# A change to a kernel

A Trainium2 kernel in raw Bass. Each change is traced through the code before it is run; then its result is given, and at the end why.

## The inputs

From the reference program:

~~~python
kernel_name = 'mk_adaln_d2_jaxref_r8_f47d68'
~~~

The reference program's inputs, by name, type and shape:

~~~text
L0_attn_x: float32 [8, 512, 128]
L0_attn_w_in: float32 [256, 128]
L0_attn_b_in: float32 [256]
L0_attn_w_out: float32 [128, 128]
L0_attn_b_out: float32 [128]
L0_attn_m_in_w: float32 [512, 128]
L0_attn_conv_w: float32 [256, 1, 4]
L0_attn_conv_b: float32 [256]
L0_attn_xproj_w: float32 [40, 256]
L0_attn_dt_w: float32 [256, 8]
L0_attn_dt_b: float32 [256]
L0_attn_A_log: float32 [256, 16]
L0_attn_Dp: float32 [256]
L0_attn_m_out_w: float32 [128, 256]
L0_ffn_wg: float32 [128, 8]
L0_ffn_W1: float32 [8, 128, 512]
L0_ffn_b1: float32 [8, 512]
L0_ffn_W2: float32 [8, 512, 128]
L0_ffn_b2: float32 [8, 128]
L0_c: float32 [8, 128]
L0_wmod: float32 [128, 768]
L1_attn_W_qkv: float32 [384, 128]
L1_attn_W_o: float32 [128, 128]
L1_ffn_router_weight: float32 [16, 128]
L1_ffn_e_bias: float32 [16]
L1_ffn_gate_w: float32 [16, 64, 128]
L1_ffn_up_w: float32 [16, 64, 128]
L1_ffn_down_w: float32 [16, 128, 64]
L1_ffn_sh_gate_w: float32 [128, 128]
L1_ffn_sh_up_w: float32 [128, 128]
L1_ffn_sh_down_w: float32 [128, 128]
L1_c: float32 [8, 128]
L1_wmod: float32 [128, 768]
~~~

## The kernel

This version passes the check below. Parts that the changes do not touch are left out, as marked.

~~~python
from contextlib import ExitStack
import concourse.bass as bass
from concourse import mybir
F32 = mybir.dt.float32
BF16 = mybir.dt.bfloat16
U32 = mybir.dt.uint32
ALU = mybir.AluOpType
ACT = mybir.ActivationFunctionType
AX = mybir.AxisListType
ds = bass.ds
P = 128
B = 8
T = 512
N = B * T
NT = N // P
NCH = 2
NS = 16
# ... lines 18 to 22 left out
UNITS = 2 * B
HP = P // 2
PAIRS_S = NS // 2
# ... lines 26 to 32 left out
    at, out = 0, {}
# ... lines 34 to 37 left out
OFF1, WIDTH1 = offsets(PACK1)
E0, F0 = 8, 512
CAP = int(N / E0 * 1.25) + 1
SLOTS = E0 * CAP
SLOT_TILES = -(-SLOTS // P)
ROWS = 112
RT = -(-CAP // ROWS)
# ... lines 45 to 59 left out
def layernorm_stage(nc, tag, W, xT, hT, scale, shift, prefetch=None, before=None):
    center = W[:, OFF1["center"][0]:OFF1["center"][1]]
    mean = W[:, OFF1["mean"][0]:OFF1["mean"][0] + 1]
    eps = W[:, OFF1["eps"][0]:OFF1["eps"][1]]
    ident = W[:, OFF1["ident"][0]:OFF1["ident"][1]]
    with ExitStack() as ctx:
        sem = lambda name: ctx.enter_context(nc.semaphore(f"{tag}_{name}"))
        sb = lambda name, w: ctx.enter_context(nc.sbuf_tensor(f"{tag}_{name}", [P, w], F32))
        ps = lambda name, w: [ctx.enter_context(nc.psum_tensor(f"{tag}_{name}{i}", [P, w], F32)) for i in range(2)]
# ... lines 69 to 77 left out
        with nc.Block() as block:
            if prefetch:
                @block.sync
                def _(sp):
# ... lines 82 to 84 left out
            def _(pe):
# ... lines 86 to 114 left out
            def _(act):
                for n in range(B + 4):
# ... lines 117 to 125 left out
                    if 0 <= b < B:
                        act.wait_ge(var_ready, b + 1)
                        nc.scalar.activation(four(sd, b), var[b % 2][:, :], ACT.Sqrt, bias=eps).then_inc(sd_ready, 1)
# ... lines 129 to 133 left out
            def _(dve):
# ... lines 135 to 151 left out
            if before:
                @block.gpsimd
                def _(pool):
                    before.pool(pool)
def dt_weights(W):
    at = OFF1["wmod0"][0] + NCH * T
    return W[:, at:at + NCH * NCH * P].rearrange("p (c m) -> p c m", c=NCH)
def mamba_stage(nc, x, pack1, W, xT, mod, identb, XP, convW, diagD, negA, sel, fold, nsel, c_rows, slots, y_tok):
    w = lambda name: W[:, OFF1[name][0]:OFF1[name][1]]
    with ExitStack() as ctx:
        sb = lambda name, shape, dt=F32: ctx.enter_context(nc.sbuf_tensor(name, shape, dt))
        ps = lambda name, n=1: ctx.enter_context(nc.psum_tensor(name, [P, n * T], F32))
        sem = lambda name: ctx.enter_context(nc.semaphore(name))
        pre = sb("pre", [P, 4 * T])
        UZ = [sb(f"UZ{i}", [P, 4 * T]) for i in range(2)]
        xd = W[0:2 * NS, OFF1["conv_w"][0]:OFF1["conv_w"][0] + T]
# ... lines 168 to 173 left out
        DU = [sb(f"DU{i}", [P, GRP, T]) for i in range(2)]
# ... lines 175 to 184 left out
        B_ready, Y_done, pp_ready, pp_copied, silu_done, softplus_step, dA_ready = (
            sem("B_ready"), sem("Y_done"), sem("pp_ready"), sem("pp_copied"), sem("silu_done"), sem("softplus_step"), sem("dA_ready"))
# ... lines 187 to 189 left out
        c_stored, c_loaded = sem("c_stored"), [sem("c_loaded0"), sem("c_loaded1")]
        dt_loaded, du_loaded = sem("dt_loaded"), sem("du_loaded")
        xtok, xn = (t[:, :, :].rearrange("p a (k d) -> p (a k) d", d=P) for t in (HS, PRS))
        small = DU[1][:, :, :].rearrange("p g t -> p (g t)")
        silu_c = small[:, 0:2 * B]
        gsign, gabs = (small[:, at:at + 4 * B].rearrange("p (l h b) -> p l h b", l=2, h=2) for at in (2 * B, 6 * B))
        mean, ssq, sd, rs = (small[:, at:at + NT] for at in range(128, 128 + 4 * NT, NT))
        xprojT = small[0:104, T:T + NCH * P]
# ... lines 198 to 202 left out
        act_made, mps_ready, mod_step = sem("act_made"), sem("mps_ready"), sem("mod_step")
        xps_ready, xT_ready, stat_step, root_step = sem("xps_ready"), sem("xT_ready"), sem("stat_step"), sem("root_step")
        nps_ready, h_ready, hp_ready, hp_done = sem("nps_ready"), sem("h_ready"), sem("hp_ready"), sem("hp_done")
        dtW_step, parts_made = sem("dtW_step"), sem("parts_made")
        y_cleared = sem("y_cleared")
# ... lines 208 to 214 stand in the diff
            if u is None:
                return FIRST.index(k)
            if isinstance(u, int):
                return first_of(u) + [x for x in ORDER if wanted(u, x, u < UNITS - 1)].index(k)
            return EACH * u + BEFORE + ORDER.index(k)
        def first_of(u):
# ... lines 221 to 230 stand in the diff
            if k == "x" and isinstance(u, int) and u >= UNITS - 4:
                return False
            return more and not (k[0] in "cz" and isinstance(u, int) and u >= UNITS - 2)
        def pe_step(pe, k, u, v, pv):
            step = k[:2] if k != "mout" and u is not None else k
            if k[-1] != "b" and (u is not None or used(u, k) >= 1):
                pe.wait_ge(pp_copied, used(u, step))
            if k == "mout":
                pe.wait_ge(fin_done, u + 1)
                for c in range(NCH):
                    last = nc.tensor.matmul(pp[:, :], w("m_out")[:, c * P:(c + 1) * P], chunk(YZ, c), start=c == 0, stop=c == NCH - 1)
            elif k[0] == "c":
                n, of = int(k[1]), v + 1 if u is not None or k.endswith("+") else v
                for tap in {"a": (0, 1), "b": (2, 3)}.get(k[-1], range(KC)):
                    last = nc.tensor.matmul(pp[:, :], convW[:, tap, n * P:(n + 1) * P], XP[:, ds((of + 1) * XW + tap, T)],
                                            start=tap == 0, stop=tap == KC - 1)
                if k.endswith("a"):
                    return
            elif k[0] == "z":
                n, of = int(k[1]), v + 1 if u is not None or k.endswith("+") else v
                last = nc.tensor.matmul(pp[:, :], w("m_in")[:, (2 + n) * P:(3 + n) * P], XP[:, ds((of + 1) * XW + PAD, T)], start=True, stop=True)
            elif k == "x":
                last = nc.tensor.matmul(pp[:, :], w("w_in")[:, (1 - pv) * P:(2 - pv) * P], XP[:, ds((u + 5 + pv) * XW + PAD, T)], start=True, stop=True)
            elif k == "xp":
                for c in range(NCH):
                    last = nc.tensor.matmul(pp[0:104, :], w("xproj")[:, c * 104:(c + 1) * 104], chunk(UZ[pv], c), start=c == 0, stop=c == NCH - 1)
            elif k[0] == "n":
                rows = slice(0, 32) if k == "n1" else slice(32, 64)
                last = nc.tensor.matmul(pp[0:104, :], nsel[rows, :], ST[pv][rows, :], start=False, stop=True, skip_group_check=True)
            else:
                n = int(k[1])
                if n == 0:
                    pe.wait_ge(silu_done, v + 2 if u is not None else 1)
                for c in range(NCH):
                    last = nc.tensor.matmul(pp[:, :], dtW[:, c, n * P:(n + 1) * P], chunk(UZ[pv], c), start=c == 0, stop=c == NCH - 1)
            last.then_inc(pp_ready, 1)
# ... lines 267 to 273 left out
        def pe_turn(pe, u, p, more):
            for j in range(3, NS + 3):
                if j + 2 < NS:
                    pe_spread(pe, 16 * u + j + 2, j + 2, p, False)
                elif more:
# ... lines 279 to 286 stand in the diff
                    pe.wait_ge(fin_done, u + 1)
                    for c in range(NCH):
                        nc.tensor.matmul(chunk(psY, c), diagD[:, c, :], chunk(UZ[p], c), start=True, stop=False)
                pe.wait_ge(prod_ready, 16 * u + n + 5)
                for h in range(2):
# ... lines 292 to 297 stand in the diff
                act.wait_ge(fin_done, u + 1)
                nc.scalar.activation(UZ[pv][:, :], pre[:, :], ACT.Silu).then_inc(silu_done, 1)
                return
            if k == "silu_u":
                act.wait_ge(pp_copied, used(None, "c1") + 1)
                nc.scalar.activation(UZ[0][:, 0:NCH * T], pre[:, 0:NCH * T], ACT.Silu).then_inc(silu_done, 1)
                return
            if k == "silu_z":
                act.wait_ge(pp_copied, used(None, "z1") + 1)
                nc.scalar.activation(UZ[0][:, NCH * T:], pre[:, NCH * T:], ACT.Silu).then_inc(silu_done, 1)
                return
            if k == "exp":
                act.wait_ge(pp_copied, used(u, "d1") + 1)
                nc.scalar.activation(ab[:, :], ab[:, :], ACT.Exp, scale=-1.0).then_inc(softplus_step, 1)
                return
            if k == "ln":
# ... lines 314 to 316 left out
            act.wait_ge(pp_ready, used(u, k) + 1)
            if k == "mout":
                nc.scalar.copy(XP[:, ds(u * XW + PAD, T)], pp[:, ::-1] if pv else pp[:, :]).then_inc(pp_copied, 1)
            elif k[0] == "c":
                n = int(k[1])
                if u is not None or k.endswith("+"):
                    act.wait_ge(silu_done, v + 2)
                nc.scalar.activation(chunk(pre, n), pp[:, :], ACT.Identity, bias=w("conv_b")[:, n:n + 1]).then_inc(pp_copied, 1)
            elif k[0] == "z":
                if u is not None or k.endswith("+"):
                    act.wait_ge(silu_done, v + 2)
                nc.scalar.activation(chunk(pre, 2 + int(k[1])), pp[:, :], ACT.Identity).then_inc(pp_copied, 1)
            elif k == "x":
                nc.scalar.activation(XP[:, ds((u + 5) * XW + PAD, T)], pp[:, :] if pv else pp[:, ::-1], ACT.Identity,
                                     bias=w("b_in")[:, 1 - pv:2 - pv]).then_inc(pp_copied, 1)
            elif k == "xp":
                if u is not None:
                    act.wait_ge(c_stored, 16 * v)
                nc.scalar.copy(ST[pv][0:32, :], pp[0:32, :])
                nc.scalar.copy(xd[:, :], pp[0:2 * NS, :]).then_inc(pp_copied, 1)
            elif k[0] == "n":
                rows = slice(32, 64) if k == "n1" else slice(64, 96)
                nc.scalar.copy(ST[pv][rows, :], pp[rows, :]).then_inc(pp_copied, 1)
            else:
# ... lines 341 to 345 left out
                nc.scalar.activation(chunk(rl, n), pp[:, :], ACT.Relu, bias=w("dt_b")[:, n:n + 1]).then_inc(pp_copied, 1)
# ... lines 347 to 381 left out
        def dve_scan(dve, g, s, u):
            dve.wait_ge(dA_ready, g + 1)
            dve.wait_ge(prod_ready, g + 1)
            if s in ASIDE:
                dve.wait_ge(x_ready, len(ASIDE) * u + ASIDE.index(s) + 1)
# ... lines 387 to 390 left out
            nc.vector.tensor_tensor_scan(H[s % 4][:, :], decay, x, 0.0, ALU.mult, ALU.add).then_inc(scan_done, 1)
        def dve_turn(dve, u, p, more):
# ... lines 393 to 402 left out
            dve.wait_ge(pp_ready, used(u, "mout") + 1)
# ... lines 404 to 421 left out
        def pool_dt(pool, v, pv):
            pool.wait_ge(softplus_step, 2 * v + 2)
            nc.gpsimd.tensor_tensor(rl[:, :], rl[:, :], ab[:, :], ALU.add).then_inc(dtu_ready, 1)
# ... lines 425 to 427 left out
        def pool_turn(pool, u, p, more):
            for j in range(3, NS + 3):
                if j + 2 in ASIDE:
                    pool_aside(pool, j + 2, u, p)
                if j + 2 - NS in ASIDE and more:
                    pool_aside(pool, j + 2 - NS, u + 1, 1 - p)
                if j < NS:
                    pool_state(pool, 16 * u + j, j, u, p)
                elif more:
                    pool_state(pool, 16 * u + j, j - NS, u + 1, 1 - p)
                if j == 7 and more:
                    pool_dt(pool, u + 1, 1 - p)
                if j == 9 and more:
# ... lines 441 to 445 left out
        def load_b(sp, v, i):
# ... lines 447 to 449 left out
            for r in range(2):
                rows = c_rows[ds(v * 2 * NS + r * PAIRS_S + a, b - a + 1), :][0:b - a + 1:b - a, :].unsqueeze(0)
                sp.dma_start(BS[i][r * HP:(r + 1) * HP, :, :], rows.to_broadcast([HP, 2, T])).then_inc(b_loaded[i], 16)
# ... lines 453 to 462 stand in the diff
                    load_b(sp, v, q)
                sp.wait_ge(prod_ready, 16 * v + 4 * q)
                for r in range(2):
                    rows = c_rows[ds(v * 2 * NS + NS + r * PAIRS_S + 2 * q, 2), :].rearrange("i t -> (i t)").unsqueeze(0)
                    sp.dma_start(CS[q % 2][r * HP:(r + 1) * HP, :, :].rearrange("p i t -> p (i t)"),
                                 rows.to_broadcast([HP, 2 * T])).then_inc(c_loaded[q % 2], 16)
        WIDE = SLOT_TILES * ROW
        ZERO_PARTS = -(-WIDE // (GRP * T))
        GROUPS_X = [(0, 1), (1, 4), (4, B)]
        LOADS_X = [(0, 1), (1, 4), (4, 6), (6, B)]
        eps = W[:, OFF1["eps"][0]:OFF1["eps"][1]]
        scales = mod[:, :, :, :].rearrange("p l (h j) b -> p l h j b", h=2)
        half = lambda t, i: t[:, i * T:(i + 1) * T]
        slot = lambda b: XP[:, (2 * b + 2) * XW + PAD:(2 * b + 2) * XW + PAD + T]
        tokens = lambda t, g: t[:, 4 * GROUPS_X[g][0]:4 * GROUPS_X[g][1], :]
        stats = lambda t, g: t[:, 4 * GROUPS_X[g][0]:4 * GROUPS_X[g][1]]
        spread_out = lambda t, g: stats(t, g).unsqueeze(2).to_broadcast([P, 4 * (GROUPS_X[g][1] - GROUPS_X[g][0]), P])
        def pe_x(pe, b):
            for n, (first, _) in enumerate(LOADS_X):
# ... lines 482 to 488 left out
        def pe_mods(pe, first, end):
            for n in range(first, end):
                layer, j = divmod(n, 6)
                last = nc.tensor.matmul((psB if n < 2 else half(X[1], 1))[:, n * B:(n + 1) * B], w(f"wmod{layer}")[:, j * P:(j + 1) * P],
                                        silu_c[:, layer * B:(layer + 1) * B], start=True, stop=True)
            last.then_inc(mps_ready, 1)
        def pe_xn(pe, b):
            pe.wait_ge(stat_step, 6 + 6 * [b < end for _, end in GROUPS_X].index(True))
            if b == 1:
                pe.wait_ge(mod_step, 3)
            if b >= 2:
                pe.wait_ge(h_ready, b - 1)
            for k in range(4):
# ... lines 502 to 509 left out
        def pe_dt(pe, part):
            if part == 0:
                pe.wait_ge(w_loaded[3], 16)
                pe.wait_ge(hp_done, 2)
                for c in range(NCH):
                    last = nc.tensor.transpose(psY[0:104, c * P:(c + 1) * P], w("xproj")[:, c * 104:(c + 1) * 104], w("ident"))
            else:
                pe.wait_ge(dtW_step, 2)
                for c in range(NCH):
                    last = nc.tensor.matmul(psY[:, T + c * NCH * P:T + (c + 1) * NCH * P],
                                            xprojT[96:104, c * P:(c + 1) * P], w("dt_w")[96:104, :], start=True, stop=True)
            last.then_inc(dtW_step, 1)
        def act_square(act, g):
            act.wait_ge(stat_step, 6 * g + 3)
            out = small_sq(g)
            nc.scalar.activation(out, tokens(xn, g).rearrange("p k d -> p (k d)"), ACT.Square).then_inc(root_step, 1)
        def act_deviation(act, g):
            act.wait_ge(stat_step, 6 * g + 4)
            nc.scalar.activation(stats(sd, g), stats(ssq, g), ACT.Sqrt, bias=eps, scale=1.0 / P).then_inc(root_step, 1)
        def act_h(act, b):
            act.wait_ge(nps_ready, b + 1)
            if b == 0:
                act.wait_ge(mod_step, 2)
            nc.scalar.activation(slot(b), half(X[1], b % 2), ACT.Identity, scale=mod[:, 0, 1, b:b + 1], bias=mod[:, 0, 0, b:b + 1]).then_inc(h_ready, 1)
# ... lines 534 to 539 left out
        def act_nsel(act):
            pick = w("pick")
            nc.scalar.mul(nsel[:, 0:32], pick[0:64, :], 0.0)
# ... lines 543 to 549 stand in the diff
            wide = 4 * P * (GROUPS_X[g][1] - GROUPS_X[g][0])
            return DAF[:, 0:wide]
        DAF = DA[:, :, :, :].rearrange("p a c t -> p (a c t)")
        squares = lambda g: small_sq(g).rearrange("p (k d) -> p k d", d=P)
        v = nc.vector
        def dve_xT(dve, b):
            dve.wait_ge(xps_ready, b + 1)
            v.tensor_copy(half(xT, b), half(X[0], b % 2)).then_inc(xT_ready, 1)
        def dve_center(dve, g):
            for n, (first, _) in enumerate(LOADS_X):
                if GROUPS_X[g][0] <= first < GROUPS_X[g][1]:
                    dve.wait_ge(x_loaded[n], 16)
            v.tensor_reduce(stats(mean, g), tokens(xtok, g), AX.X, ALU.add).then_inc(stat_step, 1)
            dve.wait_ge(stat_step, 6 * g + 1)
            v.tensor_scalar(stats(mean, g), stats(mean, g), -1.0 / P, None, ALU.mult).then_inc(stat_step, 1)
            dve.wait_ge(stat_step, 6 * g + 2)
            v.tensor_tensor(tokens(xn, g), tokens(xtok, g), spread_out(mean, g), ALU.add).then_inc(stat_step, 1)
        def dve_squares(dve, g):
            dve.wait_ge(root_step, 2 * g + 1)
            v.tensor_reduce(stats(ssq, g), squares(g), AX.X, ALU.add).then_inc(stat_step, 1)
        def dve_normal(dve, g):
            dve.wait_ge(root_step, 2 * g + 2)
            v.reciprocal(stats(rs, g), stats(sd, g)).then_inc(stat_step, 1)
            dve.wait_ge(stat_step, 6 * g + 5)
            v.tensor_tensor(tokens(xn, g), tokens(xn, g), spread_out(rs, g), ALU.mult).then_inc(stat_step, 1)
        def dve_mods(dve):
            dve.wait_ge(mps_ready, 2)
            v.tensor_copy(mod[:, :, :, :].rearrange("p l j b -> p (l j b)")[:, 2 * B:], half(X[1], 1)[:, 2 * B:12 * B]).then_inc(mod_step, 1)
            dve.wait_ge(mod_step, 3)
            v.tensor_scalar(scales[:, 0, 1, 1, :], scales[:, 0, 1, 1, :], 1.0, None, ALU.add).then_inc(mod_step, 1)
            v.tensor_scalar(scales[:, 1, :, 1, :], scales[:, 1, :, 1, :], 1.0, None, ALU.add).then_inc(mod_step, 1)
            for layer in range(2):
                gate = scales[:, layer, :, 2, :]
                v.tensor_scalar(gsign[:, layer], gate, 0.0, 2.0, ALU.is_ge, ALU.mult).then_inc(mod_step, 1)
                v.scalar_tensor_tensor(gabs[:, layer], gate, -1.0, gate, ALU.mult, ALU.max).then_inc(mod_step, 1)
            dve.wait_ge(mod_step, 9)
            for layer in range(2):
                v.tensor_scalar(gabs[:, layer], gabs[:, layer], 0.25, None, ALU.max).then_inc(mod_step, 1)
            dve.wait_ge(mod_step, 11)
            for layer in range(2):
                v.scalar_tensor_tensor(scales[:, layer, :, 2, :], gsign[:, layer], -1.0, gabs[:, layer], ALU.add, ALU.mult).then_inc(mod_step, 1)
        with nc.Block() as block:
            @block.sync
            def _(sp):
                def load(n, first, last):
                    sp.dma_start(W[:, first:last], pack1[:, first:last]).then_inc(w_loaded[n], 16)
                def load_x(n):
                    part = slice(4 * LOADS_X[n][0], 4 * LOADS_X[n][1])
                    sp.dma_start(xtok[:, part, :], x.rearrange("(n p) d -> p n d", p=P)[:, part, :]).then_inc(x_loaded[n], 16)
                two, w_in, xproj = OFF1["wmod0"][0] + 2 * P, OFF1["w_in"][0], OFF1["xproj"][0]
                sp.dma_start(W[:, 0:P], pack1[:, 0:P]).then_inc(ident_loaded, 16)
# ... lines 601 to 611 stand in the diff
                        sp.dma_start(negA[r * HP:(r + 1) * HP, g * PAIRS_S:(g + 1) * PAIRS_S],
                                     pack1[g % 2 * HP:(g % 2 + 1) * HP, at:at + PAIRS_S]).then_inc(a_loaded, 16)
                sp.wait_ge(parts_made, 1)
                rows = slots[0:SLOT_TILES * P, :].rearrange("(p n) d -> p (n d)", p=P)
                for at in range(0, WIDE, GRP * T):
                    wide = min(GRP * T, WIDE - at)
                    sp.dma_start(rows[:, at:at + wide], zeros[:, 0:wide]).then_inc(zeroed, 16)
# ... lines 619 to 621 left out
                with sp.Fori(0, B - 2) as i:
# ... lines 623 to 628 left out
            def _(pe):
                pe.sem_inc(Y_done, 6)
                pe.wait_ge(ident_loaded, 16)
                pe_x(pe, 0)
                pe.wait_ge(act_made, 1)
# ... lines 634 to 660 left out
                pe.wait_ge(act_made, 2)
# ... lines 662 to 671 left out
                for s in range(5):
                    pe_spread(pe, s, s, 0, True)
                    if s != 1:
                        pe_step(pe, FIRST[9 + max(0, s - 1)], None, 0, 0)
# ... lines 676 to 678 left out
                with pe.Fori(0, B - 2) as i:
# ... lines 680 to 684 left out
                pe.wait_ge(pp_copied, used(UNITS - 1, "mout") + 1)
# ... lines 686 to 690 left out
            def _(act):
                act.wait_ge(w_loaded[0], 16)
                nc.scalar.activation(silu_c, W[:, OFF1["c0"][0]:OFF1["c1"][1]], ACT.Silu).then_inc(act_made, 1)
                nc.scalar.activation(small[:, 2 * T:2 * T + 1], eps, ACT.Sqrt)
                act_square(act, 0)
                act_deviation(act, 0)
                act.wait_ge(ident_loaded, 16)
                nc.scalar.copy(identb[:, :], w("ident"))
                act_nsel(act)
                act_h(act, 0)
                act.wait_ge(w_loaded[2], 16)
# ... lines 702 to 713 stand in the diff
                act_step(act, "d1", None, 0, 0)
                act_step(act, "exp", None, 0, 0)
                act.wait_ge(a_loaded, 128)
                nc.scalar.activation(negA[:, :], negA[:, :], ACT.Exp).then_inc(act_made, 1)
                act.wait_ge(act_made, 3)
                nc.scalar.mul(negA[:, :], negA[:, :], -1.0).then_inc(act_made, 1)
                act_step(act, "ln", None, 0, 0)
                act_h(act, 3)
                act_step(act, "xp", None, 0, 0)
                act_h(act, 4)
                act_step(act, "n1", None, 0, 0)
                act_h(act, 5)
                act_step(act, "n2", None, 0, 0)
                act_h(act, 6)
                act_step(act, "z0", None, 0, 0)
                act_h(act, 7)
                act_step(act, "z1", None, 0, 0)
                act_inputs(act, 1)
                act.wait_ge(act_made, 4)
# ... lines 733 to 739 left out
                with act.Fori(0, B - 2) as i:
# ... lines 741 to 745 left out
                act.wait_ge(pp_ready, used(UNITS - 1, "mout") + 2)
                nc.scalar.copy(XP[:, UNITS * XW + PAD:UNITS * XW + PAD + T], pp[:, ::-1]).then_inc(pp_copied, 1)
            @block.vector
            def _(dve):
                dve_center(dve, 0)
                dve_xT(dve, 0)
                dve.wait_ge(mps_ready, 1)
                v.tensor_copy(mod[:, 0, 0:2, :].rearrange("p j b -> p (j b)"), psB[:, 0:2 * B]).then_inc(mod_step, 1)
                dve.wait_ge(mod_step, 1)
                v.tensor_scalar(mod[:, 0, 1, :], mod[:, 0, 1, :], 1.0, None, ALU.add).then_inc(mod_step, 1)
# ... lines 756 to 776 stand in the diff
                nc.vector.memset(YZ[:, :], 0.0).then_inc(fin_done, 1)
                dve.sem_inc(scan_done, 2)
                dve.wait_ge(fin_done, 1)
# ... lines 780 to 786 left out
                with dve.Fori(0, B - 2) as i:
# ... lines 788 to 793 left out
            def _(pool):
# ... lines 795 to 802 left out
                nc.gpsimd.tensor_copy(sel[:, :, :].rearrange("k (i r) m -> k i r m", r=2), w("pick")[0:96, 0:NS].rearrange("k (r i) -> k i r", r=2).unsqueeze(3).to_broadcast([96, PAIRS_S, 2, HP])).then_inc(parts_made, 1)
                pool.wait_ge(ident_loaded, 16)
                nc.gpsimd.tensor_tensor(fold[:, :], w("ident")[:, 0:HP], w("ident")[:, HP:P], ALU.add).then_inc(parts_made, 1)
# ... lines 806 to 808 left out
                pool.sem_inc(prod_ready, 4)
# ... lines 810 to 821 left out
class MambaOutputs:
    def __init__(self, nc, ctx, W, XP, xT, gate):
        self.nc, self.W, self.XP, self.xT, self.gate = nc, W, XP, xT, gate
        self.ps = [ctx.enter_context(nc.psum_tensor(f"wo_ps{i}", [P, T], F32)) for i in range(2)]
        self.gated = [ctx.enter_context(nc.sbuf_tensor(f"wo_gated{i}", [P, T], F32)) for i in range(2)]
        sem = lambda name: ctx.enter_context(nc.semaphore(name))
# ... lines 828 to 838 left out
    def dve(self, dve, b):
# ... lines 840 to 842 left out
        self.nc.vector.tensor_scalar(self.gated[b % 2][:, :], self.ps[b % 2][:, :], self.W[:, OFF1["b_out"][0]:OFF1["b_out"][1]],
                                     self.gate(b), ALU.add, ALU.mult).then_inc(self.gated_ready, 1)
    def pool(self, pool):
        for b in range(B):
            pool.wait_ge(self.gated_ready, b + 1)
            x = self.xT[:, b * T:(b + 1) * T]
            self.nc.gpsimd.tensor_tensor(x, x, self.gated[b % 2][:, :], ALU.add).then_inc(self.x_ready, 1)
def route_stage(nc, W, W2, hT, slots, cw, W3, pack3):
    w = lambda name: W2[:, OFF2[name][0]:OFF2[name][1]]
    G = NT // GT
    with ExitStack() as ctx:
        sb = lambda name, shape, dt=F32: ctx.enter_context(nc.sbuf_tensor(name, shape, dt))
        sem = lambda name: ctx.enter_context(nc.semaphore(name))
# ... lines 856 to 863 left out
        ps = lambda name, shape: [ctx.enter_context(nc.psum_tensor(f"{name}{i}", shape, F32)) for i in range(2)]
# ... lines 865 to 871 left out
        with nc.Block() as block:
            @block.sync
            def _(sp):
# ... lines 875 to 877 left out
            def _(pe):
# ... lines 879 to 903 left out
            def _(act):
# ... lines 905 to 911 left out
            def _(dve):
# ... lines 913 to 932 left out
                def place(q):
# ... lines 934 to 941 left out
                    v.tensor_tensor(pos[:, :, :], psPN[p][:, 0, :].rearrange("p (t e) -> p t e", e=E0),
                                    tot[:, :, :].rearrange("p e t -> p t e"), ALU.add).then_inc(counted, 1)
# ... lines 944 to 964 left out
            def _(pool):
# ... lines 966 to 974 left out
def experts_stage(nc, W, W2, slots, y_tok, w1, b1, w2):
# ... lines 976 to 978 left out
    with ExitStack() as ctx:
        sb = lambda name, shape, dt=F32: ctx.enter_context(nc.sbuf_tensor(name, shape, dt))
        sem = lambda name: ctx.enter_context(nc.semaphore(name))
# ... lines 982 to 989 left out
        yt = sb("yt", [P, E0 * RT * P])
        tps = [ctx.enter_context(nc.psum_tensor(f"stp{i}", [P, 4, P], F32)) for i in range(2)]
        psH = [ctx.enter_context(nc.psum_tensor(f"psH{i}", [P, HALF], F32)) for i in range(4)]
        psO = [ctx.enter_context(nc.psum_tensor(f"psO{i}", [P, P], F32)) for i in range(2)]
        s_loaded = [sem(f"s_loaded{i}") for i in range(4)]
        w_loaded = [sem(f"ew_loaded{i}") for i in range(2)]
        tps_ready, sT_ready, H_ready, hs_ready, O_ready, yt_ready = (
            sem("stp_ready"), sem("sT_ready"), sem("H_ready"), sem("hs_ready"), sem("O_ready"), sem("yt_ready"))
# ... lines 998 to 1001 left out
        with nc.Block() as block:
            @block.sync
            def _(sp):
                for i in range(4):
                    sp.dma_start(stok[:, cuts[i]:cuts[i + 1], :], src[:, cuts[i]:cuts[i + 1], :]).then_inc(s_loaded[i], 16)
                with sp.Fori(0, E0 // 2) as i:
                    for q in range(2):
                        e = 2 * i + q
                        sp.wait_ge(O_ready, RT * e + RT)
                        sp.dma_start(W1R[q][:, :], w1[ds(e * P, P), :]).then_inc(w_loaded[q], 16)
                        sp.dma_start(B1R[q][:, :], b1[ds(e * P, P), :]).then_inc(w_loaded[q], 16)
                        sp.dma_start(W2R[q][:, :, :], w2[ds(e * F0, F0), :].rearrange("(c p) d -> p c d", p=P)).then_inc(w_loaded[q], 16)
            @block.tensor
            def _(pe):
                pe.sem_inc(O_ready, 2 * RT)
                pe.sem_inc(H_ready, 8)
                for g, tiles in enumerate(groups):
                    if tiles[0] in cuts:
                        pe.wait_ge(s_loaded[cuts.index(tiles[0])], 16)
                    if g >= 2:
                        pe.wait_ge(sT_ready, g - 1)
                    for k, t in enumerate(tiles):
                        if t in cuts:
                            pe.wait_ge(s_loaded[cuts.index(t)], 16)
# ... lines 1026 to 1028 left out
                with pe.Fori(0, E0 // 2) as i:
                    for q in range(2):
                        pe.wait_ge(w_loaded[q], 48 * i + 48)
                        for n, (at, wide) in enumerate(parts):
                            for f in range(NF):
                                k = 16 * i + 8 * q + 4 * n + f
                                pe.wait_ge(hs_ready, k + 1)
                                nc.tensor.matmul(psH[f][:, 0:wide], W1R[q][:, f * P:(f + 1) * P],
                                                 sT[:, ds((2 * i + q) * CAP + at, wide)], start=True, stop=True).then_inc(H_ready, 1)
                    for q in range(2):
                        pe.wait_ge(hs_ready, 16 * i + 8 * q + 12)
                        for r in range(RT):
                            rows = min(ROWS, CAP - r * ROWS)
                            pe.wait_ge(yt_ready, RT * (2 * i + q) + r + 1)
                            for f in range(NF):
                                last = nc.tensor.matmul(psO[r % 2][0:rows, :], hs[q][:, f, r * ROWS:r * ROWS + rows],
                                                        W2R[q][:, f, :], start=f == 0, stop=f == NF - 1)
# ... lines 1046 to 1056 stand in the diff
                        for n, (at, wide) in enumerate(parts):
                            for f in range(NF):
                                act.wait_ge(H_ready, 16 * i + 8 * q + 4 * n + f + 9)
                                nc.scalar.activation(hs[q][:, f, at:at + wide], psH[f][:, 0:wide], ACT.Gelu,
                                                     bias=B1R[q][:, f:f + 1]).then_inc(hs_ready, 1)
            @block.vector
            def _(dve):
# ... lines 1064 to 1068 left out
                dve.wait_ge(ids_loaded, 16 * E0)
# ... lines 1070 to 1073 left out
                spare = w("overflow")[0:ROWS, :]
                v.tensor_tensor(empty[:, 0:NT], empty[:, 0:NT], spare, ALU.mult).then_inc(id_step, 1)
                v.scalar_tensor_tensor(empty[:, NT:], spare[:, 0:E0 * RT - NT], float(N), empty[:, NT:], ALU.add, ALU.mult).then_inc(id_step, 1)
# ... lines 1077 to 1089 stand in the diff
                for e in range(E0):
                    for r in range(RT):
                        rows = min(ROWS, CAP - r * ROWS)
                        pool.wait_ge(yt_ready, RT * e + r + 1 + 2)
                        nc.gpsimd.indirect_dma_start(y_tok, bass.IndirectOffsetOnAxis(ap=row_at[0:rows, RT * e + r:RT * e + r + 1], axis=0),
                                                     yt[0:rows, (RT * e + r) * P:(RT * e + r + 1) * P], None).then_inc(stored, 16)
                pool.wait_ge(stored, 16 * E0 * RT)
def attention_stage(nc, W, W3, tiles, scratch_q, scratch_k, m_scratch, hT, xT, identb, gate, y_tok, cw, moe_gate, scale, shift):
# ... lines 1098 to 1104 left out
    with ExitStack() as ctx:
        sb = lambda name, shape, dt=F32: ctx.enter_context(nc.sbuf_tensor("a_" + name, shape, dt))
        ps = lambda name: ctx.enter_context(nc.psum_tensor("a_" + name, [P, T], F32))
        sem = lambda name: ctx.enter_context(nc.semaphore("a_" + name))
# ... lines 1109 to 1127 left out
        psO, mb = ps("psO"), ps("mb")
# ... lines 1129 to 1180 left out
        def pe_use(pe, name, n, t2, p1):
# ... lines 1182 to 1191 left out
            elif name[0] == "M":
                rows = mb[:, 0:T // 2].bitcast(BF16)
# ... lines 1194 to 1300 left out
        def act_turn(act, c):
            for slot in SLOTS_T:
# ... lines 1303 to 1306 left out
                if slot == 2 and c.more_m:
                    act.wait_ge(mb_ready, 9 if isinstance(c.t, int) and c.t == 0 else v_used(c.t))
                    nc.scalar.copy(HB[:, :], hT[:, ds((c.t + 1) * T, T)]).then_inc(act_copy, 1)
                if slot in PART_SLOTS and c.more_p:
                    act_part(act, c.t + 2, PART_SLOTS[slot])
                if slot % 2 == 0:
# ... lines 1313 to 1318 left out
                    nc.scalar.copy(OT[(slot // 2 - 1) % 2][:, :], psO[:, :]).then_inc(O_copied, 1)
# ... lines 1320 to 1346 left out
        def dve_use(dve, name, n, t, t2, p1):
# ... lines 1348 to 1365 left out
            elif name[0] == "M":
                half = "AB".index(name[1])
                rows = mb[:, 0:T // 2].bitcast(BF16)
                if not isinstance(t, int) or t >= 0:
                    dve.wait_ge(m_loaded[half], 16 * t + 16)
                v.tensor_copy(MTS[half][:, :], rows[0:24, :]).then_inc(mb_used, 1)
            elif name == "F":
                v.tensor_copy(OF[:, :], mb[:, :]).then_inc(mb_used, 1)
            else:
                x = xT[:, ds(t * T, T)]
                v.scalar_tensor_tensor(x, mb[:, :], gate(t), x, ALU.mult, ALU.add).then_inc(mb_used, 1)
# ... lines 1377 to 1388 left out
        def pool_rope(pool, b, x, step, used):
            q = parts[x]
            if step == 0:
                pool.wait_ge(mb_used, used)
                if x or b > 0:
                    pool.wait_ge(part_step, 4 * b + 2 * x)
                nc.gpsimd.tensor_tensor(QR[:, :], TA[:, :], TB[:, :], ALU.add).then_inc(rope_step, 1)
# ... lines 1396 to 1415 left out
        def send_maxima(sp, b, half, used, pb):
            sp.wait_ge(mb_used, used)
            rows = m_scratch[ds(48 * b + 24 * half, 24), :]
            sp.dma_start(rows, MTS[half][:, :]).then_inc(m_stored[half], 16)
            sp.wait_ge(m_stored[half], 16 * b + 16)
            sp.dma_start(qst[pb][MROW:MROW + 3, half * 8 * T:(half + 1) * 8 * T],
                           rows.rearrange("(s h) t -> s (h t)", s=3)).then_inc(m_loaded[half], 16)
# ... lines 1423 to 1425 left out
        eps = W[:, OFF1["eps"][0]:OFF1["eps"][1]]
# ... lines 1427 to 1459 left out
        def act_square(act, b):
            act.wait_ge(copied, b + 1)
            if b >= 2:
                act.wait_ge(var_ready, b - 1)
            nc.scalar.activation(sq[b % 2][:, :], tile(hT, b), ACT.Square).then_inc(sq_ready, 1)
        def act_deviation(act, b):
            act.wait_ge(var_ready, b + 1)
            nc.scalar.activation(four(sd, b), psO[:, 0:4], ACT.Sqrt, bias=eps).then_inc(sd_ready, 1)
# ... lines 1468 to 1470 left out
        def dve_residual(dve, b):
            dve.wait_ge(gps_ready, b + 1)
            nc.vector.scalar_tensor_tensor(tile(xT, b), psS[0][:, :], moe_gate(b), tile(xT, b), ALU.mult, ALU.add).then_inc(x_ready, 1)
# ... lines 1474 to 1491 left out
        def act_lead(act, n):
            if n + 1 < B:
                act_weights(act, n + 1)
            if n - 1 < B:
                act_square(act, n - 1)
            if n - 2 < B:
                act_deviation(act, n - 2)
            act_shift(act, n - 4)
# ... lines 1500 to 1507 left out
        with nc.Block() as block:
            @block.sync
            def _(sp):
# ... lines 1511 to 1533 left out
            def _(pe):
# ... lines 1535 to 1566 left out
                pe.sem_inc(PV_done, 1)
# ... lines 1568 to 1582 left out
            def _(act):
                nc.scalar.activation(warm[:, :], eps, ACT.Sqrt)
# ... lines 1585 to 1587 left out
                act_square(act, 0)
                act_deviation(act, 0)
                act_square(act, 1)
# ... lines 1591 to 1596 left out
                act_deviation(act, 1)
                act_part(act, 0, 0)
                act_square(act, 2)
# ... lines 1600 to 1603 left out
                act_deviation(act, 2)
                act_part(act, 0, 3)
                act_square(act, 3)
                act_weights(act, 5)
# ... lines 1608 to 1619 stand in the diff
                turns(act, lambda c: act_turn(act, c))
            @block.vector
            def _(dve):
# ... lines 1623 to 1659 left out
            def _(pool):
# ... lines 1661 to 1678 left out
def group_stage(nc, W, W4, hT, xT, gate, c_tok, out):
# ... lines 1680 to 1690 left out
    with ExitStack() as ctx:
        sb = lambda name, shape, dt=F32: ctx.enter_context(nc.sbuf_tensor("g_" + name, shape, dt))
        ps = lambda name: ctx.enter_context(nc.psum_tensor("g_" + name, [P, T], F32))
        sem = lambda name: ctx.enter_context(nc.semaphore("g_" + name))
# ... lines 1695 to 1710 left out
        c_stored, stored = sem("c_stored"), [sem("stored0"), sem("stored1")]
# ... lines 1712 to 1748 left out
        with nc.Block() as block:
            @block.tensor
            def _(pe):
# ... lines 1752 to 1780 left out
            def _(act):
                act_queue(act, "L", 0)
                for i in range(END):
# ... lines 1784 to 1786 left out
                    if i < CHUNKS:
# ... lines 1788 to 1790 left out
                        nc.scalar.activation(SG[i % 2][:, :], psG[i % 2][:, :], ACT.Silu).then_inc(SG_ready, 1)
# ... lines 1792 to 1797 left out
            def _(pool):
# ... lines 1799 to 1803 left out
            def _(dve):
# ... lines 1805 to 1813 left out
                for at, x, y in ((0, g4[:, :, :, 0], g4[:, :, :, 1]), (1, g4[:, :, :, 2], g4[:, :, :, 3]),
# ... lines 1815 to 1817 left out
                    v.tensor_tensor(pair[:, :, :, at], x, y, ALU.add).then_inc(step, 1)
# ... lines 1819 to 1851 left out
                for i in range(EARLY, CHUNKS + LAG + 2):
# ... lines 1853 to 1866 left out
                    if c == FC - 1 and n >= 4:
                        dve.wait_ge(D_done, FC * b + FC)
                        v.scalar_tensor_tensor(batch(xT, b), psY[b % 2][:, :], gate(b), batch(xT, b), ALU.mult, ALU.add).then_inc(x_done, 1)
            @block.sync
            def _(sp):
                o = out.rearrange("(n p) d -> p n d", p=P)
                rows = c_tok.rearrange("(c r) n -> r c n", r=2)
# ... lines 1874 to 1896 left out
def program(nc, ins, out):
    with ExitStack() as ctx:
        sb = lambda name, shape, dt=F32: ctx.enter_context(nc.sbuf_tensor(name, shape, dt))
        W = sb("W", [P, WIDTH1])
# ... lines 1901 to 1905 left out
        slots = nc.dram_tensor("slot_rows", (SLOT_TILES * P + N, ROW), F32).ap()
        y_tok = nc.dram_tensor("y_tok", (SLOT_TILES * P + E0 * RT * P, P), F32).ap()
        c_rows = nc.dram_tensor("c_rows", (UNITS * 2 * NS, T), F32).ap()
        XP = sb("work", [P, (UNITS + 1) * XW])
        hT, W3, tiles, W4 = XP[:, 0:N], XP[:, N:N + WIDTH3], XP[:, N + WIDTH3:N + WIDTH3 + 5 * T], XP[:, N:N + WIDTH4]
        with ExitStack() as mamba:
            msb = lambda name, shape, dt=F32: mamba.enter_context(nc.sbuf_tensor(name, shape, dt))
# ... lines 1913 to 1917 left out
            nsel = msb("nsel", [64, 104], BF16)
# ... lines 1919 to 1928 left out
        c_tok = nc.dram_tensor("c_tok", (E1, N), F32).ap()
        group_stage(nc, W, W4, hT, xT, modv(1, 5), c_tok, out)
def kernel(**inputs):
# ... lines 1932 to 1948 left out
    xp = m["xproj_w"]
# ... lines 1950 to 1995 left out
    ins["slots"] = nc.dram_tensor("slots", (SLOT_TILES * P + N, P), F32).ap()
    ins["scratch_q"] = nc.dram_tensor("scratch_q", (2, 3, 3, P, T), BF16).ap()
    ins["scratch_k"] = nc.dram_tensor("scratch_k", (2, 3, P, T), BF16).ap()
    ins["m_scratch"] = nc.dram_tensor("m_scratch", (B * 48, T), BF16).ap()
# ... lines 2000 to 2004 left out
~~~

## The check

Each version is built for the chip and then run in the instruction-level simulator with its race detector on. The run must end, and the outputs must be finite and agree with the reference within bounds. A version can fail by a data race, a semaphore race, a deadlock, NaN or inf, wrong values, a read of memory that it has not written, or a refusal by the build. The simulator fills memory that was never written with NaN and refuses most reads of bytes that still belong to an earlier tile. The race detector takes semaphore waits and drains, with what follows from them, as order. Queue order serves between TensorE's matmuls and transposes, except in the row-tile case below; on another engine it does not order a compute instruction's write after an earlier compute instruction's read, whatever the distance. It also counts as data races, when nothing orders them, two engines on one PSUM bank and 32-partition quadrant, reads included; two matmuls from different row tiles of one tiling mode into one bank and quadrant; and two Pool instructions in which different Q7 cores both read or both write the same 16 partitions, the cores being counted from each operand's start partition. A wait on an engine's compute instruction covers its earlier compute instructions. Most reads of SBUF or PSUM bytes last written under another tensor's name are refused, padding included.

## Change 1, to the kernel above

~~~diff
--- before.py
+++ after.py
@@ -208,7 +208,7 @@
         chunk = lambda t, c: t[:, c * T:(c + 1) * T]
         both = lambda t: t.rearrange("p (c t) -> p c t", c=NCH)
         ASIDE = (3, 7, 11, 15)
-        ORDER = ("mout", "d0", "d1", "x", "xp", "n1", "n2", "c0", "c1", "z0", "z1")
+        ORDER = ("mout", "d0", "d1", "xp", "n1", "n2", "c0", "c1", "z0", "z1", "x")
         FIRST = ("c0", "c1", "d0", "d1", "xp", "n1", "n2", "z0", "z1", "c0+", "c1+", "z0+", "z1+")
         BEFORE, EACH = len(FIRST), len(ORDER)
         def used(u, k):
@@ -221,10 +221,10 @@
             if isinstance(u, int):
                 return BEFORE + sum(wanted(j, x, j < UNITS - 1) for j in range(u) for x in ORDER)
             return EACH * u + BEFORE
-        PE_AT = {3: ("mout",), 4: ("d0",), 5: ("d1",), 6: ("x",), 8: ("xp",), 10: ("n1",), 11: ("n2",),
-                 12: ("c0a",), 13: ("c0b",), 14: ("c1a",), 15: ("c1b",), 16: ("z0",), 17: ("z1",)}
-        ACT_AT = {3: ("silu", "mout"), 4: ("d0",), 5: ("d1", "exp"), 6: ("ln",), 7: ("x",), 9: ("xp",), 10: ("n1",), 11: ("n2",),
-                  13: ("c0",), 15: ("c1",), 16: ("z0",), 17: ("z1",)}
+        PE_AT = {3: ("mout",), 4: ("d0",), 5: ("d1",), 8: ("xp",), 10: ("n1",), 11: ("n2",),
+                 12: ("c0a",), 13: ("c0b",), 14: ("c1a",), 15: ("c1b",), 16: ("z0",), 17: ("z1",), 18: ("x",)}
+        ACT_AT = {3: ("silu", "mout"), 4: ("d0",), 5: ("d1", "exp"), 6: ("ln",), 9: ("xp",), 10: ("n1",), 11: ("n2",),
+                  13: ("c0",), 15: ("c1",), 16: ("z0",), 17: ("z1",), 18: ("x",)}
         def wanted(u, k, more):
             if k == "mout":
                 return True
@@ -279,8 +279,9 @@
                     if j + 2 == NS:
                         pe.wait_ge(pp_copied, used(u, "n2") + 1)
                     pe_spread(pe, 16 * u + j + 2, j + 2 - NS, 1 - p, False)
-                for k in PE_AT.get(j, ()):
-                    if wanted(u, k, more):
+                steps = [k for k in PE_AT.get(j, ()) if wanted(u, k, more)]
+                for k in steps:
+                    if k != "x":
                         pe_step(pe, k, u, u + 1, 1 - p)
                 n = j - 3
                 if n == 0:
@@ -292,6 +293,8 @@
                     last = nc.tensor.matmul(psY[h * HP:(h + 1) * HP, n % 2 * T:(n % 2 + 1) * T], fold[:, :], chunk(PR[n % 4], h),
                                             start=False, stop=n >= NS - 2)
                 last.then_inc(Y_done, 1)
+                if "x" in steps:
+                    pe_step(pe, "x", u, u + 1, 1 - p)
         def act_step(act, k, u, v, pv):
             if k == "silu":
                 act.wait_ge(pp_copied, first_of(u))
@@ -453,10 +456,14 @@
         def send_c(sp, v, pv, u):
             sp.wait_ge(dtu_ready, 2 * v + 1)
             spread_halves(sp, rl, DT[pv], dt_loaded)
-            sp.wait_ge(pp_copied, used(u, "xp") + 1)
-            sp.dma_start(c_rows[ds(v * 2 * NS, 2 * NS), :], xd[:, :]).then_inc(c_stored, 16)
+            if u is not None:
+                sp.wait_ge(pp_copied, used(u, "xp") + 1)
+                sp.dma_start(c_rows[ds(v * 2 * NS, 2 * NS), :], xd[:, :]).then_inc(c_stored, 16)
             sp.wait_ge(dtu_ready, 2 * v + 2)
             spread_halves(sp, ab, DU[pv], du_loaded)
+            if u is None:
+                sp.wait_ge(pp_copied, used(u, "xp") + 1)
+                sp.dma_start(c_rows[ds(v * 2 * NS, 2 * NS), :], xd[:, :]).then_inc(c_stored, 16)
             sp.wait_ge(c_stored, 16 * v + 16)
             for q in range(4):
                 if q < 2:
@@ -543,7 +550,7 @@
             nc.scalar.mul(nsel[:, 96:104], pick[0:64, 0:8], 0.0)
             nc.scalar.mul(nsel[32:64, 32:64], pick[32:64, :], 0.0)
             nc.scalar.mul(nsel[0:32, 32:64], pick[0:32, :], -1.0)
-            nc.scalar.mul(nsel[:, 64:96], pick[0:64, :], -1.0)
+            nc.scalar.mul(nsel[:, 64:96], pick[0:64, :], -1.0).then_inc(act_made, 1)
         def small_sq(g):
             if g == 0:
                 return YZ[:, 0:T]
@@ -601,11 +608,11 @@
                 load_x(0)
                 load(0, P, two)
                 load(1, two, w_in)
+                load_x(1)
                 load(2, w_in, xproj)
-                load_x(1)
-                load(3, xproj, WIDTH1)
                 load_x(2)
                 load_x(3)
+                load(3, xproj, WIDTH1)
                 for g in range(GRP):
                     for r in range(2):
                         at = OFF1["a_log"][0] + g // 2 * NS + r * PAIRS_S
@@ -702,12 +709,11 @@
                 act_inputs(act, 0)
                 act_square(act, 1)
                 act_deviation(act, 1)
-                nc.scalar.activation(small[:, 2 * T + 1:2 * T + 2], eps, ACT.Silu).then_inc(act_made, 1)
                 act_step(act, "c0", None, 0, 0)
+                act_square(act, 2)
                 act_step(act, "c1", None, 0, 0)
+                act_deviation(act, 2)
                 act_step(act, "silu_u", None, 0, 0)
-                act_square(act, 2)
-                act_deviation(act, 2)
                 act_h(act, 1)
                 act_step(act, "d0", None, 0, 0)
                 act_h(act, 2)
@@ -756,21 +762,19 @@
                 dve_squares(dve, 0)
                 dve_normal(dve, 0)
                 dve_center(dve, 1)
+                dve_mods(dve)
                 dve_xT(dve, 1)
-                dve_mods(dve)
-                dve_xT(dve, 2)
                 dve_squares(dve, 1)
+                dve_center(dve, 2)
                 dve_normal(dve, 1)
                 dve.wait_ge(dtW_step, 1)
                 v.tensor_copy(xprojT, psY[0:104, 0:NCH * P]).then_inc(dtW_step, 1)
-                dve_xT(dve, 3)
-                dve_center(dve, 2)
+                dve_xT(dve, 2)
+                dve_squares(dve, 2)
                 dve.wait_ge(dtW_step, 3)
                 v.tensor_copy(dtW[:, :, :], psY[:, T:].rearrange("p (c m) -> p c m", c=NCH)).then_inc(dtW_step, 1)
-                dve_xT(dve, 4)
-                dve_squares(dve, 2)
                 dve_normal(dve, 2)
-                for b in range(5, B):
+                for b in range(3, B):
                     dve_xT(dve, b)
                 nc.vector.memset(DA[:, :, :, 0], 0.0).then_inc(stat_step, 1)
                 dve.wait_ge(stat_step, 19)
@@ -1046,11 +1050,11 @@
                             last.then_inc(O_ready, 1)
             @block.scalar
             def _(act):
+                act.sem_inc(hs_ready, 4)
                 act.wait_ge(s_loaded[3], 16)
                 for e in range(E0):
                     rows = slots[e * CAP:e * CAP + RT * ROWS, :].rearrange("(r p) d -> p r d", p=ROWS)
                     act.dma_start(ids[:, e * RT:e * RT + RT, :], rows[:, :, P:ROW].bitcast(U32)).then_inc(ids_loaded, 16)
-                act.sem_inc(hs_ready, 4)
                 with act.Fori(0, E0 // 2) as i:
                     for q in range(2):
                         act.wait_ge(O_ready, RT * (2 * i + q) + RT)
@@ -1077,13 +1081,11 @@
                 dve.wait_ge(id_step, 4)
                 v.tensor_tensor(row_at[:, :], idf[:, :], empty[:, :], ALU.add).then_inc(id_step, 1)
                 dve.sem_inc(yt_ready, 2)
-                with dve.Fori(0, E0 // 2) as i:
-                    for q in range(2):
-                        for r in range(RT):
-                            rows = min(ROWS, CAP - r * ROWS)
-                            dve.wait_ge(O_ready, RT * (2 * i + q) + r + 1 + 2 * RT)
-                            nc.vector.tensor_tensor(yt[0:rows, ds(((2 * i + q) * RT + r) * P, P)], psO[r % 2][0:rows, :],
-                                                    w("b2")[0:rows, ds((2 * i + q) * P, P)], ALU.add).then_inc(yt_ready, 1)
+                for e in range(E0):
+                    for r in range(RT):
+                        rows, at = min(ROWS, CAP - r * ROWS), (RT * e + r) * P
+                        dve.wait_ge(O_ready, RT * e + r + 1 + 2 * RT)
+                        v.tensor_tensor(yt[0:rows, at:at + P], psO[r % 2][0:rows, :], w("b2")[0:rows, e * P:(e + 1) * P], ALU.add).then_inc(yt_ready, 1)
             @block.gpsimd
             def _(pool):
                 pool.wait_ge(id_step, 5)
@@ -1608,12 +1610,10 @@
                 act_square(act, 4)
                 act_deviation(act, 3)
                 act_weights(act, 6)
-                for n in range(6, B + 1):
+                for n in range(6, B + 4):
                     act_lead(act, n)
                 for step in range(4):
                     act_part(act, 1, step)
-                for n in range(B + 1, B + 4):
-                    act_lead(act, n)
                 act.sem_inc(O_copied, 1)
                 for k in range(2):
                     act_exps(act, 0, k)
~~~

### Trace

1. The diff, hunk by hunk.
- `ORDER`: "x" moves to the end. `PE_AT`/`ACT_AT`: "x" goes to j = 18. Touches the numbering of `pp_ready`/`pp_copied` and PSUM `pp`.
- `pe_turn`: "x" is issued after the fold matmuls of that j.
- `send_c`: for `u is None` the `c_rows` store moves after the `ab` spread. Semaphores `pp_copied`, `c_stored`, `dtu_ready`.
- `act_nsel`: its last mul increments `act_made`.
- Sync loads: `load_x(1)` goes earlier, `load(3)` goes last.
- ACT prologue: the Silu with an `act_made` increment is removed; `act_square(2)` and `act_deviation(2)` are interleaved with c0/c1.
- DVE prologue: `dve_mods`, `dve_xT`, `dve_center(2)`, `dve_squares(2)` and `dve_normal(1)` are reordered. Semaphore `stat_step`.
- Experts ACT: `sem_inc(hs_ready, 4)` moves first. Experts DVE: the `Fori` becomes an unrolled loop.
- Attention ACT: four `act_part` calls move after the last `act_lead`.

2. `ORDER` and "x". `used(u, k)` for None is `FIRST.index(k)` and for an integer u is `first_of(u)` plus the index in the filtered `ORDER`; otherwise it is `EACH * u + BEFORE + ORDER.index(k)`. Does the issue order match? PE order per turn is mout (3), d0 (4), d1 (5), xp (8), n1 (10), n2 (11), c0, c1, z0 (16), z1 (17), x (18). That is the new tuple. ACT order by `ACT_AT` is mout, d0, d1, xp, n1, n2, c0, c1, z0, z1, x, the same. `range(3, NS + 3)` reaches j = 18, so the step is issued. In `pe_step` "x" waits `pp_copied >= used(u, "x")`, which is z1's copy. The numbering agrees. The input of a later turn is written to slot u + 5 and c0 reads slot v + 1 = u + 2, so a one-turn delay leaves room.

3. `pe_turn` at j = 18. n = 15, the last fold matmul increments `Y_done`, then "x" follows on the same queue. `steps` also holds other keys at other j, all issued before the fold as earlier. The wait on `pp_copied` for z1's copy comes from ACT at slot 17, which waits `pp_ready` of z1, issued at j = 17. No cycle in the printed lines.

4. `send_c` with u None. The store now follows the wait `dtu_ready >= 2 * v + 2` and the second spread. `dtu_ready` comes from Pool after `softplus_step`, which ACT raises at "exp" and "ln", both issued before `act_step(act, "xp", None, 0, 0)`. The wait `used(None, "xp") + 1` = 5 is met after that copy. `c_stored` still rises by 16 before the wait of 16. This closes.

5. `act_made`. Old: silu_c gives 1, the removed Silu gave 2, the Exp of negA gives 3 and the mul gives 4. New: silu_c 1, the nsel mul 2, Exp 3, mul 4. The waits on 3 and 4 in ACT keep their meaning, and `pe.wait_ge(act_made, 2)` now passes earlier, after `identb` and `nsel` are written. The removed Silu wrote only one scratch column, `small[:, 2 * T + 1:2 * T + 2]`. The count stands.

6. Sync loads. Each load has its own semaphore (`w_loaded[n]`, `x_loaded[n]`), so a different order of issue alters no count. The `a_loaded` transfers follow unchanged.

7. DVE prologue, with `stat_step` counted by hand. `dve_center` increments three times, with waits `6 * g + 1` and `6 * g + 2` between. `dve_squares` increments once, and `dve_normal` twice, with the wait `6 * g + 5` between. The rest check: three groups of 6 make 18, the memset of `DA` makes 19, and the code waits `stat_step, 19`. So these DVE instructions account for every increment.
- `dve_center(0)`: 1, 2, 3. `dve_squares(0)`: 4. `dve_normal(0)`: 5, then the wait on 5 passes, 6.
- `dve_center(1)`: 7 (wait 7), 8 (wait 8), 9.
- `dve_mods` and `dve_xT(1)`: these raise `mod_step` and `xT_ready` only.
- `dve_squares(1)`: waits `root_step >= 3`, which `act_square(1)` gives after `stat_step` 9. Value 10.
- New next: `dve_center(dve, 2)`. The reduce makes 11.

8. Question: does the wait that follows pass? In `dve_center` with g = 2 the line is `dve.wait_ge(stat_step, 6 * g + 1)`, which is 13. The value is 11. The two missing increments are those of `dve_normal(1)`, which the new text places after `dve_center(dve, 2)` on the same VectorE queue. In the old order `dve_normal(1)` ran first, so the reduce made 13 and the wait passed. The diff leaves `dve_center` unchanged.

9. Can another engine supply the two? ACT's `act_square` and `act_deviation` increment `root_step` and only wait on `stat_step`. The total of 19 in step 7 leaves no increment over for anyone else. VectorE is an independent instruction stream that takes its queue strictly in order, as the Trainium skill's page on PSUM says of ScalarE, VectorE and GpSimdE. So the queue stands at the wait and `dve_normal(1)` is never reached.

10. What follows the stall. ACT then waits in `act_square(2)` for 15, and PE's `pe_xn` for groups 1 and 2 waits for 12 and 18. None of them increments `stat_step`, so nothing releases VectorE.

11. Remaining places. `hs_ready` gets its 4 ahead of the slot waits, and nothing printed reads it earlier to harm. The unrolled experts loop keeps `RT * e + r + 1 + 2 * RT`, the same numbers as `e = 2 * i + q`. In attention, `act_part(1)` follows the leads; the lines of its partners are left out.

12. Weighing. The stall in step 8 is met in the first stage and on every schedule, since value and threshold are fixed numbers: 11 against 13. No earlier step gives a race or a refusal in printed lines. The forecast is that the run stops with VectorE waiting for ever on `stat_step`.

Verdict before the run: it deadlocks (chance of passing: 2 in 100).

### Result

The version deadlocked.

~~~text
DeadlockException: Deadlock detected!
simulate(): machine quiescent with 39 timeline(s) still parked — deadlock:
  core 0 I-1435: parked on SemWait { wait: SyncWait { sync_type: semaphore, id: 136, ant_name: Some("stat_step"), wait_mode: sem_ge_imm, wait_value: Some(15), wait_reg: None }, receive_overhead_ns: 8 }
  core 0 I-2236: parked on SemWait { wait: SyncWait { sync_type: semaphore, id: 136, ant_name: Some("stat_step"), wait_mode: sem_ge_imm, wait_value: Some(13), wait_reg: None }, receive_overhead_ns: 7 }
[cut]
~~~

## Trying a fix

Step 8 found it: I-2236 waiting for 13 is `dve_center(dve, 2)` at 11, and I-1435 waiting for 15 is `act_square(act, 2)`; the rest is cut. The repair puts both increments of `dve_normal(dve, 1)` first. Lower thresholds alone would let PE's 12 pass before `xn` is normalised.

~~~diff
--- before.py
+++ after.py
@@ -766,6 +766,6 @@
                 dve_xT(dve, 1)
                 dve_squares(dve, 1)
+                dve_normal(dve, 1)
                 dve_center(dve, 2)
-                dve_normal(dve, 1)
                 dve.wait_ge(dtW_step, 1)
                 v.tensor_copy(xprojT, psY[0:104, 0:NCH * P]).then_inc(dtW_step, 1)
~~~

The counts become 10 for `dve_squares(dve, 1)`, 11 and 12 for `dve_normal(dve, 1)`, and 13 to 15 for `dve_center(dve, 2)`, so every fixed wait fits. No tensor, space or semaphore is added. The remaining risk is a second deadlock that this one hid: the PE order around `pe_dt` and `pe_x`, and the partners of the moved `act_part` calls, stand in left-out lines. A pass is somewhat more likely than not. Chance of passing: 66 in 100.

The patched version passed the check.

The pass confirms the order of the counts: `dve_normal(dve, 1)` now brings `stat_step` to 12 before `dve_center(dve, 2)` starts at 13. The patch cures the fault, though it was not run on a chip. It gives up one part of the new order, centring group 2 ahead of `dve_normal(dve, 1)`; `dve_center(dve, 2)` still precedes the waits on `dtW_step`. The second deadlock that the forecast feared in left-out lines did not appear.

## Why change 1 failed

On a queue taken in order, a wait cannot count an increment that stands behind it. That follows from the Trainium skill's PSUM page, which calls VectorE's queue strict FIFO, together with the code's arithmetic. Before the change, VectorE finished the six increments of each group before it started the next, which the fixed `6 * g` formulas assume.

A chip would hang as well: the skill's page on debugging hangs lists unsatisfiable semaphore waits as a cause (not run).

The trace in hindsight. The forecast was right, by the true cause: step 8 decides it, and steps 7 and 9 supply the count and the absence of another source.

Step 2 is false in "c0 reads slot v + 1 = u + 2". In a turn v = u + 1 and `of` = v + 1 = u + 2, and the operand starts at `(of + 1) * XW`, so the slot is u + 3. Slot u + 5 still lies ahead of it.

Step 4 rests partly on left-out lines: the increment of "ln" and the second `dtu_ready` are not printed. The deadlock left the later stages untested; the patched version keeps those edits and passes.

To carry over. When calls that increment one shared semaphore are reordered on an in-order queue, recount the value at each wait in the new order, on every engine that waits on it, since a fixed formula per group may ask for increments queued behind the wait.
